# A change to a kernel

A Trainium2 kernel in Tile for eight cores. Each change is traced through the code before it is run; then its result is given, and at the end why.

## The inputs

From the reference program:

~~~python
kernel_name = 'mk_seq_postln_d1_jaxref_r4_756a73'
~~~

The reference program's inputs, by name, type and shape, before any split over the cores:

~~~text
L0_attn_batch: bfloat16 [16, 1024, 256]
L0_attn_W_qkv: bfloat16 [256, 768]
L0_attn_u_qkv: bfloat16 [768]
L0_attn_sigma_qkv: bfloat16 [1]
L0_attn_W_proj: bfloat16 [256, 256]
L0_attn_u_proj: bfloat16 [256]
L0_attn_sigma_proj: bfloat16 [1]
L0_ffn_weight_fp8: bfloat16 [256, 256]
L0_ffn_bias: bfloat16 [256]
L0_ffn_input_scale: bfloat16 [1]
L0_ffn_weight_scale: bfloat16 [1]
~~~

## The kernel

This version passes the check below. Parts that the changes do not touch are left out, as marked.

~~~python
import numpy as np
import concourse.bass as bass
from concourse.kernels.custom_comms.mesh import tile_mesh_allgather_device
from concourse import mybir
from concourse.libnrt import PhysicalAddress, get_dma_mask_from_physical, logical_to_physical_core_id
F32 = mybir.dt.float32
BF16 = mybir.dt.bfloat16
I32 = mybir.dt.int32
ALU = mybir.AluOpType
ACTF = mybir.ActivationFunctionType
P = 128
D = 256
HEADS = 16
SEQ = 1024
NB = 2
NT = SEQ // P
EPS = 1e-5
CHUNKS = [(0, 0, 4), (1, 0, 4), (0, 4, 4), (1, 4, 2), (1, 6, 1), (1, 7, 1)]
CAPS = (1, 2, 2)
PEW = "pe"
TAIL_PRI = {"last": 0, "guard": 1}
PELAT = 1.2
DVE_AHEAD = 0.9
def input_shard_spec():
    return {"L0_attn_batch": (("core_a", "core_b", "hbm"), None, None)}
def chunk_units(supers, qt0, nqt):
    stream = []
    for si, sup in enumerate(supers):
        pairs = [(g, a) for g, sh in sup for a in (4 * sh, 4 * sh + 2)]
        tails = []
        for g, a in pairs:
            for j in range(nqt):
                rest = [[("F", si, (g, a + e), qt0 + j, qt0 + q) for q in range(j + 1, nqt)] for e in range(2)]
                d = [("D", si, (g, a), qt0 + j)]
                stream += rest[0] + rest[1] + d if j == 1 and nqt == 4 else d + rest[0] + rest[1]
                tails.append(((g, a), qt0 + j))
        stream += [("T", si, tails[i:i + 2]) for i in range(0, len(tails), 2)]
        stream += [("F", si, (g, a + e), kt, qt0 + j) for g, a in pairs for e in range(2) for kt in range(qt0)
                   for j in range(nqt)]
    return [stream[c:c + 4] for c in range(0, len(stream), 4)]
def kernel(tc, ins, outs):
    nc = tc.nc
# ... lines 43 to 49 left out
    with contextlib.ExitStack() as st:
        cpool = st.enter_context(tc.tile_pool(name="const", bufs=1))
        work = st.enter_context(tc.tile_pool(name="work", bufs=2))
        ppool = st.enter_context(tc.tile_pool(name="pp", bufs=9))
        spsum = st.enter_context(tc.tile_pool(name="spsum", bufs=1, space=bass.MemoryType.PSUM))
        mpsum = st.enter_context(tc.tile_pool(name="mpsum", bufs=3, space=bass.MemoryType.PSUM))
        xs = cpool.tile([P, NB * NT, D], BF16, name="xs")
        ident = cpool.tile([P, P], BF16, name="ident")
        par = cpool.tile([P, 8], F32, name="par")
        wqkv = cpool.tile([P, 2, 3 * D], BF16, name="wqkv")
        uq = cpool.tile([1, 3 * D], BF16, name="uq")
        wp = cpool.tile([P, 2, D], BF16, name="wp")
        up = cpool.tile([P, D], BF16, name="up")
        wf = cpool.tile([P, 2, D], BF16, name="wf")
        bias = cpool.tile([P, D], BF16, name="bias")
        scal = cpool.tile([P, 4], BF16, name="scal")
# ... lines 66 to 76 left out
        zero = cpool.tile([P, 512], BF16, name="zero")
        nc.vector.memset(zero[:], 0.0)
        warm = cpool.tile([P, 1], F32, name="warm")
        nc.vector.memset(warm[:], 0.0)
        nc.scalar.activation(warm[:], warm[:], ACTF.Exp)
        ones = cpool.tile([P, P], F32, name="ones")
        nc.vector.memset(ones[:], 1.0)
        nc.sync.dma_start(out=xs[:, 8:12, :], in_=xsrc[:, 8:12, :])
        kA = cpool.tile([P, 4, 2, NB * SEQ], BF16, name="kA")
        kD = cpool.tile([P, 4, 2, NB * NT, 4, 64], BF16, name="kD")
        kAz = kA[:].rearrange("p a g t -> p (a g) t")
        kDz = kD[:].rearrange("p a g (n t) x w -> p (a g) n (t x w)", t=2)
        def clear_k(blk):
            nc.sync.dma_start(out=kAz[:, :, blk * 512:(blk + 1) * 512],
                              in_=zero[:].unsqueeze(1).to_broadcast([P, 8, 512]))
            for n in range(2):
                nc.sync.dma_start(out=kDz[:, :, 2 * blk + n, :], in_=zero[:].unsqueeze(1).to_broadcast([P, 8, 512]))
        def k_full(g, a, t):
            if a % 2 == 0:
                return kA[:, a // 2, g, t * P:(t + 1) * P]
            return kD[:, a // 2, g, t, 1:3, :].rearrange("p x w -> p (x w)")
        ones_b = cpool.tile([1, P], BF16, name="ones_b")
# ... lines 99 to 108 left out
        flags = cpool.tile([P, 8, 1], F32, name="flags")
        recs = cpool.tile([P, NB * NT * HEADS], F32, name="recs")
        rec_pos = [0]
        half = cpool.tile([P, 4], F32, name="half")
        nc.gpsimd.memset(half[:], 0.5)
        mhalf = cpool.tile([P, 4], F32, name="mhalf")
        nc.gpsimd.memset(mhalf[:], -0.5)
        xTs = {}
        def new_xT(blk):
            xTs[blk] = work.tile([P, 2, 512], BF16, tag="xT", name="xT")
        new_xT(0)
        qT = cpool.tile([P, 2, NB * SEQ], BF16, name="qT")
        v17 = cpool.tile([P, NB * NT, 2, 8, 17], BF16, name="v17")
        vlo = [cpool.tile([P, 4, 2, 8, 17], BF16, name=f"vlo{i}") for i in range(2)]
        vhi = [cpool.tile([P, 4, 2, 8, 17], BF16, name=f"vhi{i}") for i in range(2)]
# ... lines 124 to 127 left out
        tri = cpool.tile([P, 64], BF16, name="tri")
        nc.gpsimd.memset(tri[:], 1.0)
        for lo in (0, 64):
            nc.gpsimd.affine_select(out=tri[lo:lo + 64], in_=tri[lo:lo + 64], pattern=[[1, 64]], compare_op=ALU.is_ge,
                                    fill=0.0, base=0, channel_multiplier=-1)
        def split_v(blk):
            ts = slice(4 * blk, 4 * blk + 4)
            for dst, lo, o in ((vlo[blk // 2], 0, (0, 64)), (vhi[blk // 2], 64, (64, 0))):
                for r in range(2):
                    nc.sync.dma_start(out=dst[o[r]:o[r] + 64, :, r], in_=v17[lo:lo + 64, ts, r])
        osb = xs
        every = [nc.dram_tensor(f"every{ci}", [P, 7, c[2], D], BF16) for ci, c in enumerate(CHUNKS)]
        def sigma(w, u, ncols, nm, pool, tag, act):
            wu = cpool.tile([P, 2], F32, name=f"wu_{nm}")
            for c in (1, 0):
                junk = work.tile([P, 3 * D], BF16, tag="junk", name="junk", bufs=1)
# ... lines 144 to 146 left out
            wub = cpool.tile([P, 2], BF16, name=f"wub_{nm}")
# ... lines 148 to 150 left out
            ps = pool.tile([P, 512], F32, tag=tag, name="sig_ps")
# ... lines 152 to 156 left out
            sq = cpool.tile([P, 2], F32, name=f"sq_{nm}")
            rsb = cpool.tile([P, 8], F32, name=f"rsb_{nm}")
# ... lines 159 to 169 left out
            tot = pool.tile([P, 512], F32, tag=tag, name="sig_tot")
            nc.tensor.matmul(tot[:, 0:2], lhsT=ones[:], rhs=sq[:], start=True, stop=True)
            yield PEW
            r = cpool.tile([P, 1], F32, name=f"r_{nm}")
# ... lines 174 to 176 left out
            ratio = cpool.tile([P, 1], F32, name=f"ratio_{nm}")
# ... lines 178 to 181 left out
        def k_mm(blk, g, pool, tag):
            kp = pool.tile([P, 512], F32, tag=tag, name="k_ps")
            for h in range(2):
                nc.tensor.matmul(kp[:], lhsT=wqkv[:, h, D + g * P:D + (g + 1) * P], rhs=xTs[blk][:, h, :],
                                 start=(h == 0), stop=(h == 1))
            kf = work.tile([P, 512], BF16, tag="kf", name="kf")
            return kp, kf
        def k_mask(blk, g, kf, which):
            tok = slice(blk * 512, (blk + 1) * 512)
            ts = slice(blk * 4, blk * 4 + 4)
            for a in which:
                for o, i in k_dst(a, g, tok, ts, slice(0, P), kf):
                    nc.vector.tensor_scalar(o, i, par[:, a:a + 1], None, op0=ALU.mult)
        def k_dst(a, g, tok, ts, ps, kf):
            if a % 2 == 0:
                yield kD[ps, a // 2, g, ts, 0:4:3, :], kf[ps, :].rearrange("p (t x w) -> p t x w", x=2, w=64)
                yield kA[ps, a // 2, g, tok], kf[ps, :]
            else:
                yield kD[ps, a // 2, g, ts, 1:3, :].rearrange("p t x w -> p t (x w)"), kf[ps, :].rearrange("p (t w) -> p t w", w=P)
        def q_mm(blk, g, pool, tag):
            qp = pool.tile([P, 512], F32, tag=tag, name="q_ps")
            for h in range(2):
                nc.tensor.matmul(qp[:], lhsT=wqkv[:, h, g * P:(g + 1) * P], rhs=xTs[blk][:, h, :],
                                 start=(h == 0), stop=(h == 1))
            return qp
        def q_ev(blk, g, qp):
            tok = slice(blk * 512, (blk + 1) * 512)
            nc.vector.tensor_scalar(qT[:, g, tok], qp[:], qsc[:], None, op0=ALU.mult)
        def v_part(blk, tt, pool, tag, act):
            t0 = blk * 4
            vp = pool.tile([P, 2, D], F32, tag=tag, name="v_ps")
            for t in range(2):
                a = (tt * 2 + t) * P
                for h in range(2):
                    nc.tensor.matmul(vp[:, t, :], lhsT=xTs[blk][:, h, a:a + P], rhs=wqkv[:, h, 2 * D:3 * D],
                                     start=(h == 0), stop=(h == 1))
            yield PEW
            vv = vp[:].rearrange("p t (i r e) -> p t r i e", r=2, e=16)
            for t in range(2):
                nc.vector.tensor_copy(v17[:, t0 + tt * 2 + t, :, :, 0:16], vv[:, t])
            if tt == 1:
                split_v(blk)
            yield (2.0 if blk == 3 else -1.0), 0.7, True
        hooks = {}
        def mask_gen(blk, g, kf):
            for a in range(0, 8, 2):
                k_mask(blk, g, kf, (a, a + 1))
                yield 0, 0.8
        def kq_gen(blk, g):
            kp, kf = k_mm(blk, g, mpsum, "m")
            yield PEW
            nc.vector.tensor_copy(kf[:], kp[:])
            if blk in (1, 3):
                tok = slice(blk * 512, (blk + 1) * 512)
                for a in range(8):
                    for o, i in k_dst(a, g, tok, slice(blk * 4, blk * 4 + 4), slice(16 * a, 16 * a + 16), kf):
                        if len(i.shape) == 4:
                            for y_ in range(2):
                                nc.sync.dma_start(out=o[:, :, y_, :], in_=i[:, :, y_, :])
                        else:
                            nc.sync.dma_start(out=o, in_=i)
            else:
                hooks["spawn"](f"mask{blk}_{g}", mask_gen(blk, g, kf))
            yield (2.0 if blk == 3 else -1.0), 0.66, True
            qp = q_mm(blk, g, mpsum, "m")
            yield PEW
            q_ev(blk, g, qp)
            yield (2.0 if blk == 3 else -1.0), 0.66, True
        def qkv_gen(blk):
            t0 = blk * 4
            new_xT(blk)
            tp = mpsum.tile([P, 2, 512], BF16, tag="m", name="xt_ps")
            for h in range(2):
                for t in range(4):
                    nc.tensor.transpose(tp[:, h, t * P:(t + 1) * P], xs[:, t0 + t, h * P:(h + 1) * P], ident[:])
            yield PEW
            for h in range(2):
                nc.vector.tensor_copy(xTs[blk][:, h, :], tp[:, h, :])
            yield 0.2, 1.2, True
            for g in range(2):
                yield from kq_gen(blk, g)
        def v_gen(blk):
            for tt in range(2):
                yield from v_part(blk, tt, mpsum, "m", False)
        M_ALL = {mybir.EngineType.PE, mybir.EngineType.Activation, mybir.EngineType.DVE, mybir.EngineType.SP}
        order = st.enter_context(tc.manual_schedule(engines=M_ALL))
        ub = spsum.tile([P, 2, 512], F32, tag="s2", name="ub")
        ub = ub[:].rearrange("p c w -> p (c w)")
        wps = mpsum.tile([P, 512], F32, tag="m", name="wps")
        ub = ub[:, 0:3 * D]
        def keep_warm(ps, n, cols):
            for _ in range(n):
                nc.tensor.matmul(ps[:, 0:cols], lhsT=zero[:, 0:P], rhs=zero[:, 0:cols], start=True, stop=True,
                                 skip_group_check=True)
# ... lines 276 to 280 left out
        xt_a = spsum.tile([P, 2, 512], F32, tag="s1", name="xt_a")
        xt_b = spsum.tile([P, 1, 512], F32, tag="s0", name="xt_b")
        sg = sigma(wqkv, ub, 3 * D, "qkv", mpsum, "m", True)
        q0 = cpool.tile([P, 512], BF16, name="q0")
        sig2 = cpool.tile([P, 1], F32, name="sig2")
        qsc = cpool.tile([P, 1], F32, name="qsc")
# ... lines 287 to 307 left out
        def start_rest():
            nc.vector.tensor_scalar(qT[:, 0, 0:512], q0[:], qsc[:], None, op0=ALU.mult)
            k_mask(0, 0, kf0, (4, 5, 6, 7))
        def rest0():
            yield from kq_gen(0, 1)
        s12 = cpool.tile([P, 1], F32, name="s12")
        sc_f = cpool.tile([P, 4], F32, name="sc_f")
        inv_is = cpool.tile([P, 1], F32, name="inv_is")
        eps2 = cpool.tile([P, 1], F32, name="eps2")
        is2 = cpool.tile([P, 1], F32, name="is2")
        eis2 = cpool.tile([P, 1], F32, name="eis2")
        tail = [False]
        bias_z = cpool.tile([P, D], F32, name="bias_z")
        wfT = cpool.tile([P, 2, D], BF16, name="wfT")
        fsc = sc_f[:, 3:4]
        def prep():
            yield from sigma(wp, up[:], D, "proj", mpsum, "m", False)
            nc.vector.tensor_copy(sc_f[:], scal[:])
            r12 = cpool.tile([P, 1], F32, name="r12")
            root = cpool.tile([P, 1], F32, name="root12")
            nc.vector.tensor_tensor(r12[:], rat["qkv"][:], rat["proj"][:], op=ALU.mult)
            nc.gpsimd.tensor_tensor(root[:], r12[:], half[:, 0:1], op=ALU.pow)
            yield 1.8, 0.3
            nc.vector.scalar_tensor_tensor(out=s12[:], in0=root[:], scalar=sc_f[:, 0:1], in1=sc_f[:, 1:2], op0=ALU.mult, op1=ALU.mult)
            ais = cpool.tile([P, 1], F32, name="ais")
            nc.vector.scalar_tensor_tensor(out=ais[:], in0=sc_f[:, 2:3], scalar=-1.0, in1=sc_f[:, 2:3], op0=ALU.mult, op1=ALU.max)
            nc.vector.reciprocal(inv_is[:], ais[:])
            nc.vector.tensor_tensor(is2[:], ais[:], ais[:], op=ALU.mult)
            nc.vector.tensor_scalar(eis2[:], is2[:], EPS, None, op0=ALU.mult)
            nc.vector.scalar_tensor_tensor(out=eps2[:], in0=inv_is[:], scalar=EPS, in1=inv_is[:], op0=ALU.mult, op1=ALU.mult)
            nc.vector.tensor_scalar(bias_z[:], bias[:], inv_is[:], None, op0=ALU.mult)
            yield 0.2, 1.0, True
            wft_ps = mpsum.tile([P, 2, D], BF16, tag="m", name="wft_ps")
            for i in range(2):
                for o in range(2):
                    nc.tensor.transpose(wft_ps[:, i, o * P:(o + 1) * P], wf[:, o, i * P:(i + 1) * P], ident[:])
            yield PEW
            nc.vector.tensor_copy(wfT[:], wft_ps[:])
            yield 0.2, 0.4
        class Chunk:
            pass
        def make_chunk(ci, b, qt0, nqt):
            ch = Chunk()
            ch.ci, ch.b, ch.qt0, ch.nqt = ci, b, qt0, nqt
            ch.attn = work.tile([P, 4, D], BF16, tag="attn", name="attn", bufs=4)
            hgs = [(0, 0), (0, 1), (1, 0), (1, 1)]
            per = {1: 2, 2: 2, 3: 2, 4: 1}[nqt]
            ch.supers = [hgs[i:i + per] for i in range(0, 4, per)]
            ch.units = []
            ch.avt = {}
            ch.left = {}
            ch.units = chunk_units(ch.supers, qt0, nqt)
            for u in ch.units:
                for blk in u:
                    ch.left[blk[1]] = ch.left.get(blk[1], 0) + 1
            return ch
# ... lines 364 to 367 left out
        def emit_qk(G):
            ch = G.ch
            G.s_ps = spsum.tile([P, G.cap, 512], F32, tag="s%d" % G.slot, name="s_ps")
            def qcols(g, c0, n):
                return q0[:, c0:c0 + n] if G.raw else qT[:, g, c0:c0 + n]
            for i, u in enumerate(G.us):
                segs = []
                for c, blk in enumerate(u):
                    if blk[0] == "F":
                        _, _, (g, a), kt, qt = blk
                        key = (g, a, kt)
                        if segs and segs[-1][0] == key and segs[-1][1] + segs[-1][2] == qt:
                            segs[-1][2] += 1
                        else:
                            segs.append([key, qt, 1, c])
                    else:
                        segs.append([blk, None, None, c])
                for key, qlo, nq, c in segs:
                    o = G.s_ps[:, i, c * P:]
                    if qlo is not None:
                        g, a, kt = key
                        nc.tensor.matmul(o[:, 0:nq * P], lhsT=k_full(g, a, ch.b * NT + kt),
                                         rhs=qcols(g, ch.b * SEQ + qlo * P, nq * P), start=True, stop=True)
                    elif key[0] == "D":
                        _, _, (g, a), t = key
                        tok = ch.b * SEQ + t * P
                        lhsT = kD[:, a // 2, g, ch.b * NT + t, 0:2, :].rearrange("p x w -> p (x w)")
                        nc.tensor.matmul(o[:, 0:P], lhsT=lhsT, rhs=qcols(g, tok, P), start=True, stop=True)
                    else:
                        for x, ((g, a), t) in enumerate(key[2]):
                            tok = ch.b * SEQ + t * P + 64
                            lhsT = kD[:, a // 2, g, ch.b * NT + t, 2:4, :].rearrange("p x w -> p (x w)")
                            nc.tensor.matmul(o[:, 64 * x:64 * x + 64], lhsT=lhsT, rhs=qcols(g, tok, 64),
                                             start=True, stop=True)
        def emit_exp(G):
            n = len(G.us)
            p_sb = ppool.tile([P, 2, 512], BF16, tag="p", name="p_sb")
# ... lines 405 to 422 left out
        def emit_av(G):
            ch = G.ch
            nqt, qt0, b = ch.nqt, ch.qt0, ch.b
            evs = []
            for i, u in enumerate(G.us):
                for c, blk in enumerate(u):
                    si = blk[1]
                    first = si not in ch.avt
                    if first:
                        ch.avt[si] = mpsum.tile([P, nqt, len(ch.supers[si]), 4, 17], F32, tag="m", name="av_ps")
                    av = ch.avt[si]
                    ch.left[si] -= 1
                    last = ch.left[si] == 0
                    p_blk = G.p_sb[:, i, c * P:(c + 1) * P]
                    if blk[0] == "F":
                        _, _, (g, a), kt, qt = blk
                        gi = ch.supers[si].index((g, a // 4))
                        nc.tensor.matmul(av[:, qt - qt0, gi, a % 4, :], lhsT=p_blk,
                                         rhs=v17[:, b * NT + kt, a % 2, 4 * g + a // 2, :],
                                         start=first, stop=last, skip_group_check=True)
                    elif blk[0] == "D":
                        _, _, (g, a), t = blk
                        gi = ch.supers[si].index((g, a // 4))
                        nc.tensor.matmul(av[:, t - qt0, gi, a % 4:a % 4 + 2, :], lhsT=p_blk,
                                         rhs=vlo[b][:, t % 4, :, 4 * g + a // 2, :],
                                         start=first, stop=last, skip_group_check=True)
                    else:
                        for x, ((g, a), t) in enumerate(blk[2]):
                            gi = ch.supers[si].index((g, a // 4))
                            nc.tensor.matmul(av[64:128, t - qt0, gi, a % 4:a % 4 + 2, :],
                                             lhsT=p_blk[:, 64 * x:64 * x + 64],
                                             rhs=vhi[b][:, t % 4, :, 4 * g + a // 2, :],
                                             start=False, stop=last and x == len(blk[2]) - 1, skip_group_check=True)
                    if last:
                        evs.append((ch, si, av))
            return evs
        def evacuate(ch, si, av):
            nqt = ch.nqt
            attn_v = ch.attn[:].rearrange("p t (g s x e) -> p t g s x e", g=2, s=2, x=4)
# ... lines 462 to 481 left out
        def post(ci, b, qt0, nqt, attn, exch=True):
            t0 = b * NT + qt0
            aT_ps = mpsum.tile([P, 2, 512], BF16, tag="m", name="aT_ps")
# ... lines 485 to 487 left out
            aT = work.tile([P, 2, 256], BF16, tag="aT", name="aT", bufs=4)
            yield PEW
            nc.vector.tensor_copy(aT[:, :, :nqt * P], aT_ps[:, :, :nqt * P])
            yield 0.2, 0.07 + 0.13 * nqt, True
            y = work.tile([P, 2, D], F32, tag="y", name="y", bufs=4)
            mv = work.tile([P, 4, 2], F32, tag="mv", name="mv", bufs=4)
            rstd = work.tile([P, 4], F32, tag="rstd", name="rstd", bufs=4)
            x1 = y
            def norm_stats(src, extra):
                bss = []
                for t in range(nqt):
                    bs = work.tile([P, 6], F32, tag="bs", name="bs", bufs=8)
                    nc.vector.bn_stats(out=bs[:], in_=src[:, t, :])
                    bss.append(bs)
                    yield 0, 0.335
                for t in range(nqt):
                    nc.vector.bn_aggr(out=mv[:, t, :], in_=bss[t][:])
                if tail[0]:
                    if extra:
                        nc.scalar.activation(rstd[:, :nqt], mv[:, :nqt, 1], ACTF.Sqrt, bias=eis2[:], scale=is2[:])
                    else:
                        nc.scalar.activation(rstd[:, :nqt], mv[:, :nqt, 1], ACTF.Sqrt, bias=eps2[:])
                    yield 0.5, 0.1
                    nc.vector.reciprocal(rstd[:, :nqt], rstd[:, :nqt])
                    return
                if extra:
                    nc.vector.tensor_scalar(rstd[:, :nqt], mv[:, :nqt, 1], EPS, is2[:], op0=ALU.add, op1=ALU.mult)
                else:
                    nc.vector.tensor_scalar(rstd[:, :nqt], mv[:, :nqt, 1], eps2[:], None, op0=ALU.add)
                nc.gpsimd.tensor_tensor(rstd[:, :nqt], rstd[:, :nqt], mhalf[:, :nqt], op=ALU.pow)
                yield 1.8, 0.45
            for tt in range(0, nqt, 2):
                n = min(2, nqt - tt)
                pj = mpsum.tile([P, 2, D], F32, tag="m", name="pj")
# ... lines 522 to 526 left out
                nc.vector.scalar_tensor_tensor(
                    out=y[:, tt:tt + n, :], in0=pj[:, :n, :], scalar=s12[:], in1=xs[:, t0 + tt:t0 + tt + n, :],
                    op0=ALU.mult, op1=ALU.add)
                yield 0, 0.13 + 0.27 * n
            yield from norm_stats(y, True)
            xq = work.tile([P, 2, D], BF16, tag="xq", name="xq", bufs=4)
            pairs = [slice(t, min(t + 2, nqt)) for t in range(0, nqt, 2)]
            mags = [work.tile([P, 2, D], F32, tag="mag", name="mag") for _ in pairs]
            rqs = [work.tile([P, 2, D], F32, tag="rq", name="rq") for _ in pairs]
# ... lines 536 to 561 left out
            qT_ps = mpsum.tile([P, 2, 512], BF16, tag="m", name="qT_ps")
            for h in range(2):
                for t in range(nqt):
                    nc.tensor.transpose(qT_ps[:, h, t * P:(t + 1) * P], xq[:, t, h * P:(h + 1) * P], ident[:])
            xqT = work.tile([P, 2, 256], BF16, tag="xqT", name="xqT", bufs=4)
            yield PEW
            nc.vector.tensor_scalar(xqT[:, :, :nqt * P], qT_ps[:, :, :nqt * P], 448.0, -448.0, op0=ALU.min, op1=ALU.max)
            yield 0.2, 0.07 + 0.13 * nqt, True
            for tt in range(0, nqt, 2):
                n = min(2, nqt - tt)
                fp = mpsum.tile([P, 2, D], F32, tag="m", name="fp")
# ... lines 573 to 588 left out
        with tc.collective(replica_groups=[list(range(8))], shared_outs=[e[:] for e in every] + [flags[:]], sems=len(CHUNKS) + 1) as cc:
            def exchange(ci, b, qt0, nqt):
                t0 = b * NT + qt0
                sl = slice(t0, t0 + nqt)
                for arm in tc.SwitchCoreId([mybir.EngineType.Pool, mybir.EngineType.SP], n=128):
# ... lines 594 to 599 left out
                    else:
                        cc.wait_entry_barrier(synchronizes=[every[ci][:]])
                        total = sum(bin(get_dma_mask_from_physical(
                            logical_to_physical_core_id(base + r, arm.node_id_4), root.phys)).count("1") for r in range(1, 8))
                        cc.wait_inc(cc.sems[ci], total, acquire=[every[ci][:]])
                        nc.sync.dma_start(out=outv[0, b, :, qt0:qt0 + nqt, :], in_=osb[:, sl, :])
                        for t in range(nqt):
# ... lines 607 to 611 left out
            now = [0.0]
            def add(name, gen, pe=True):
                ent = Ent()
                ent.gen, ent.name, ent.ready, ent.pe, ent.wait = gen, name, now[0], pe, False
                fill.append(ent)
                names[name] = ent
            def spawn(name, gen):
                add(name, gen, False)
                fill.insert(0, fill.pop())
            hooks["spawn"] = spawn
            after = {"rest0": "", "mask0": "", "mask2": "", "qkv2": "rest0", "v2": "qkv2", "qkv1": "v2", "v1": "qkv1", "prep": "v2", "qkv3": "v1", "v3": "qkv3"}
            dve = [0.0]
            evict = [0.0]
            pes = [0.0]
            def step(ent):
                try:
                    y_ = next(ent.gen)
                except StopIteration:
                    fill.remove(ent)
                    names.pop(ent.name, None)
                    dve[0] = max(dve[0], now[0]) + 0.4
                    return
                if y_ is PEW:
                    ent.wait, ent.pe, ent.ready = True, False, now[0] + (0.65 if tail[0] else PELAT)
                else:
                    dve[0] = max(dve[0], now[0]) + y_[1]
                    if ent.wait:
                        evict[0] = dve[0]
                    ent.wait = False
                    ent.ready = dve[0] + y_[0]
                    ent.pe = len(y_) > 2 and y_[2]
            def run_fill(room):
                while True:
                    busy = any(e.wait for e in fill) + len(evacs) + (evict[0] > now[0] + 0.3)
                    for ent in sorted(fill, key=lambda e: not e.wait):
                        if after.get(ent.name.split("_")[0], "prep") in names:
                            continue
                        if ent.pe:
                            if busy <= room and pes[0] >= 1 and ent.ready <= now[0] + 0.4:
                                pes[0] = 0
                                step(ent)
                                break
                        elif ent.ready <= max(now[0], dve[0]) and dve[0] < now[0] + DVE_AHEAD:
                            step(ent)
                            break
                    else:
                        return
            def drain(name):
                while name in names:
                    step(names[name])
                for nm in [n for n in names if n.startswith("mask")]:
                    while nm in names:
                        step(names[nm])
            seq = []
            for ci, (b, qt0, nqt) in enumerate(CHUNKS):
                chunks[ci] = ch = make_chunk(ci, b, qt0, nqt)
                for u in ch.units:
                    if seq and seq[-1].ch is ch and len(seq[-1].us) < seq[-1].cap:
                        seq[-1].us.append(u)
                    else:
                        G = Grp()
# ... lines 673 to 676 left out
            for G in seq:
                G.starts = any((G.ch.ci, blk[1]) != last_si for u in G.us for blk in u)
                last_si = (G.ch.ci, G.us[-1][-1][1])
            need = {1: "qkv2", 2: "qkv1", 3: "qkv3"}
            def qk(i):
                if i >= len(seq):
                    return
                G = seq[i]
                if G is not seq[0] and G.ch is not seq[i - 1].ch and G.ch.ci in need:
                    drain(need[G.ch.ci])
                if G.ch.ci == 0 and any(blk[1] > 1 for u in G.us for blk in u):
                    drain("rest0")
                emit_qk(G)
            add("rest0", rest0())
            add("qkv2", qkv_gen(2))
            add("v2", v_gen(2))
            add("prep", prep(), False)
            add("qkv1", qkv_gen(1))
            add("v1", v_gen(1))
            add("qkv3", qkv_gen(3))
            add("v3", v_gen(3))
            AHEAD, LAG = 3, 3
            nbad = cpool.tile([P, 2], F32, name="nbad")
            mine = cpool.tile([P, 1], F32, name="mine")
            nrec = NB * NT * HEADS
            nlast = CHUNKS[-1][2] * HEADS
            def guard_early():
                for i, lo, hi in ((0, 0, nrec - nlast),):
                    lim = work.tile([P, 256], F32, tag="lim", name="lim", bufs=1)
                    nc.vector.tensor_scalar(lim[:, lo:hi], recs[:, lo:hi], 1e-20, 1e20, op0=ALU.max, op1=ALU.min)
                    yield 0, 0.1
                    nc.vector.scalar_tensor_tensor(out=lim[:, lo:hi], in0=lim[:, lo:hi], scalar=1.0, in1=recs[:, lo:hi],
                                                   op0=ALU.mult, op1=ALU.not_equal, accum_out=nbad[:, i:i + 1])
                    yield 0, 0.1
            evacs = []
            def av_step(j):
                if seq[j].ch.ci in need:
                    drain(need[seq[j].ch.ci].replace("qk", ""))
                for ev in emit_av(seq[j]):
                    evacs.append([now[0] + 0.9, ev, None])
                pch = seq[j].ch
                if j + 1 < len(seq) and seq[j + 1].ch is not pch:
                    evacs[-1][2] = (pch, seq[j + 1].ch is seq[-1].ch)
            def flush(all_=False):
                while evacs and (all_ or evacs[0][0] <= now[0]):
                    _, ev, done = evacs.pop(0)
                    dve[0] = max(dve[0], now[0]) + evacuate(*ev)
                    if done:
                        pch, near_end = done
                        for o in range(0, pch.nqt, 2):
                            gen = post(pch.ci, pch.b, pch.qt0 + o, min(2, pch.nqt - o), pch.attn[:, o:, :], o + 2 >= pch.nqt)
                            add(f"post{pch.ci}_{o}", gen)
                            fill[-1].ready = dve[0] + 0.2
                        if near_end:
                            add("guard0", guard_early(), False)
# ... lines 732 to 738 left out
            for i, G in enumerate(seq):
# ... lines 740 to 742 left out
                if i in (1, 2):
                    for _ in v_part(0, i - 1, mpsum, "m", False):
                        pass
                    if i == 2:
                        clear_k(1)
                        clear_k(3)
                flush()
                while i >= 6 and avp <= i - (LAG if seq[avp].diag or seq[avp].ch.ci < 3 else 1):
                    av_step(avp)
                    avp += 1
                if i >= len(seq) - 2:
                    if i == len(seq) - 2:
                        tail_ps = spsum.tile([P, seq[i - 1].cap, 512], F32, tag="s%d" % seq[i - 1].slot, name="tail_ps")
                    keep_warm(tail_ps[:, 0, :], 4, 256)
                if i > 1:
                    pes[0] += len(G.us) / (1.5 if "qkv1" in names else 2.5)
                    nxt = seq[avp:avp + 2]
                    run_fill(1 if not any(g.starts for g in nxt) else 0)
            for j in range(avp, len(seq)):
                av_step(j)
            flush(True)
            tail[0] = True
            def guard():
                for i, lo, hi in ((1, nrec - nlast, nrec),):
                    lim = work.tile([P, 256], F32, tag="lim", name="lim", bufs=1)
# ... lines 768 to 772 left out
                fps = mpsum.tile([P, 512], F32, tag="m", name="flag_ps")
# ... lines 774 to 777 left out
                cc.remote_dma_broadcast_einops(flags[:], mine[:], remote_sem=cc.sems[len(CHUNKS)], repeat="R p f -> S p R f")
                cc.wait_inc(cc.sems[len(CHUNKS)], 16, acquire=[flags[:]])
                yield 0, 0.1
            nc.scalar.activation(warm[:], ones[:, 0:1], ACTF.Sqrt)
# ... lines 782 to 787 left out
            while fill:
                order_ = sorted(fill, key=lambda e: TAIL_PRI.get(e.name, 2))
                ent = next((e for e in order_ if e.ready <= dve[0]), None)
                if ent is not order_[0] and ent is not None and not ent.pe and order_[0].ready < dve[0] + 0.2:
                    ent = None
                if ent is None:
                    dve[0] = min(e.ready for e in order_ if e.ready > dve[0])
# ... lines 795 to 801 left out
            fsum = cpool.tile([P, 1], F32, name="fsum")
            flag = cpool.tile([P, 1], I32, name="flag")
            nc.vector.tensor_reduce(fsum[:], flags[:, :, 0], axis=mybir.AxisListType.X, op=ALU.add)
            nc.vector.tensor_scalar(flag[:], fsum[:], 0.0, 1.0, op0=ALU.add, op1=ALU.min)
        def careful():
            tail[0] = False
            nc.sync.dma_start(out=xs[:], in_=xsrc[:, :, :])
            neg = cpool.tile([P, P], F32, name="neg")
# ... lines 810 to 812 left out
            for b in range(NB):
                for qt0 in (0, 4):
                    attn = work.tile([P, 4, D], BF16, tag="attn", name="attn", bufs=4)
                    for j in range(4):
# ... lines 817 to 819 left out
                        for h in range(HEADS):
                            g, a = h // 8, h % 8
                            sp = spsum.tile([P, 2, 512], F32, tag="s1", name="sp")
# ... lines 823 to 832 left out
                            mx = work.tile([P, 1], F32, tag="mx", name="mx")
                            nc.vector.tensor_reduce(mx[:], sf[:, 0:n], axis=mybir.AxisListType.X, op=ALU.max)
                            nc.vector.tensor_scalar(mx[:], mx[:], -1.0, None, op0=ALU.mult)
                            pr = ppool.tile([P, 2, 512], BF16, tag="p", name="pr")
                            pf = pr[:].rearrange("p c w -> p (c w)")
                            nc.scalar.activation(pf[:, 0:n], sf[:, 0:n], ACTF.Exp, bias=mx[:])
                            pt = spsum.tile([P, 8, P], BF16, tag="s0", name="pt")
                            for k in range(qt + 1):
                                nc.tensor.transpose(pt[:, k, :], pf[:, k * P:(k + 1) * P], ident[:])
                            pts = ppool.tile([P, 8, P], BF16, tag="p", name="pts")
                            nc.vector.tensor_copy(pts[:, 0:qt + 1, :], pt[:, 0:qt + 1, :])
                            ov = mpsum.tile([P, 512], F32, tag="m", name="ov")
# ... lines 845 to 847 left out
                            rc = work.tile([P, 1], F32, tag="rc", name="rc")
# ... lines 849 to 854 left out
        with tc.If(bad > 0):
            careful()
            all_o = nc.dram_tensor("all_o", [8, P, NB * NT, D], BF16)
            my_o = nc.dram_tensor("my_o", [P, NB * NT, D], BF16)
# ... lines 859 to 864 left out
~~~

## The check

Each version is built for the chip and then run in the instruction-level simulator with its race detector on. The run must end, and the outputs must be finite and agree with the reference within bounds. A version can fail by a data race, a semaphore race, a deadlock, NaN or inf, wrong values, a read of memory that it has not written, or a refusal by the build. The simulator fills memory that was never written with NaN and refuses most reads of bytes that still belong to an earlier tile. Tile gives a tile its slot at its first write; tiles of one tag take their slots in the order in which the code first writes them, while other ready work may be reordered; a deadlock over slots is found when the kernel is built.

## Change 1, to the kernel above

~~~diff
--- before.py
+++ after.py
@@ -15,7 +15,7 @@
 NB = 2
 NT = SEQ // P
 EPS = 1e-5
-CHUNKS = [(0, 0, 4), (1, 0, 4), (0, 4, 4), (1, 4, 2), (1, 6, 1), (1, 7, 1)]
+CHUNKS = [(0, 0, 4), (0, 4, 4), (1, 0, 4), (1, 4, 2), (1, 6, 1), (1, 7, 1)]
 CAPS = (1, 2, 2)
 PEW = "pe"
 TAIL_PRI = {"last": 0, "guard": 1}
@@ -27,16 +27,16 @@
     stream = []
     for si, sup in enumerate(supers):
         pairs = [(g, a) for g, sh in sup for a in (4 * sh, 4 * sh + 2)]
+        stream += [("F", si, (g, a + e), kt, qt0 + j) for g, a in pairs for e in range(2) for kt in range(qt0)
+                   for j in range(nqt)]
         tails = []
         for g, a in pairs:
             for j in range(nqt):
-                rest = [[("F", si, (g, a + e), qt0 + j, qt0 + q) for q in range(j + 1, nqt)] for e in range(2)]
+                rest = [("F", si, (g, a + e), qt0 + j, qt0 + q) for e in range(2) for q in range(j + 1, nqt)]
                 d = [("D", si, (g, a), qt0 + j)]
-                stream += rest[0] + rest[1] + d if j == 1 and nqt == 4 else d + rest[0] + rest[1]
+                stream += rest + d if j == 1 and nqt == 4 else d + rest
                 tails.append(((g, a), qt0 + j))
         stream += [("T", si, tails[i:i + 2]) for i in range(0, len(tails), 2)]
-        stream += [("F", si, (g, a + e), kt, qt0 + j) for g, a in pairs for e in range(2) for kt in range(qt0)
-                   for j in range(nqt)]
     return [stream[c:c + 4] for c in range(0, len(stream), 4)]
 def kernel(tc, ins, outs):
     nc = tc.nc
@@ -132,8 +132,11 @@
                                     fill=0.0, base=0, channel_multiplier=-1)
         def split_v(blk):
             ts = slice(4 * blk, 4 * blk + 4)
-            for dst, lo, o in ((vlo[blk // 2], 0, (0, 64)), (vhi[blk // 2], 64, (64, 0))):
+            for dst, lo, o in ((vlo[blk % 2], 0, (0, 64)), (vhi[blk % 2], 64, (64, 0))):
                 for r in range(2):
+                    if blk == 0 and o[r] == lo:
+                        nc.vector.tensor_copy(dst[lo:lo + 64, :, r], v17[lo:lo + 64, ts, r])
+                        continue
                     nc.sync.dma_start(out=dst[o[r]:o[r] + 64, :, r], in_=v17[lo:lo + 64, ts, r])
         osb = xs
         every = [nc.dram_tensor(f"every{ci}", [P, 7, c[2], D], BF16) for ci, c in enumerate(CHUNKS)]
@@ -221,17 +224,19 @@
                 nc.vector.tensor_copy(v17[:, t0 + tt * 2 + t, :, :, 0:16], vv[:, t])
             if tt == 1:
                 split_v(blk)
-            yield (2.0 if blk == 3 else -1.0), 0.7, True
+                if blk < 2:
+                    clear_k(blk + 2)
+            yield (2.0 if blk > 1 else -1.0), 0.7, True
         hooks = {}
         def mask_gen(blk, g, kf):
             for a in range(0, 8, 2):
                 k_mask(blk, g, kf, (a, a + 1))
                 yield 0, 0.8
-        def kq_gen(blk, g):
+        def k_gen(blk, g):
             kp, kf = k_mm(blk, g, mpsum, "m")
             yield PEW
             nc.vector.tensor_copy(kf[:], kp[:])
-            if blk in (1, 3):
+            if blk > 1:
                 tok = slice(blk * 512, (blk + 1) * 512)
                 for a in range(8):
                     for o, i in k_dst(a, g, tok, slice(blk * 4, blk * 4 + 4), slice(16 * a, 16 * a + 16), kf):
@@ -242,12 +247,13 @@
                             nc.sync.dma_start(out=o, in_=i)
             else:
                 hooks["spawn"](f"mask{blk}_{g}", mask_gen(blk, g, kf))
-            yield (2.0 if blk == 3 else -1.0), 0.66, True
+            yield (2.0 if blk > 1 else -1.0), 0.66, True
+        def q_part(blk, g):
             qp = q_mm(blk, g, mpsum, "m")
             yield PEW
             q_ev(blk, g, qp)
-            yield (2.0 if blk == 3 else -1.0), 0.66, True
-        def qkv_gen(blk):
+            yield (2.0 if blk > 1 else -1.0), 0.66, True
+        def q_gen(blk):
             t0 = blk * 4
             new_xT(blk)
             tp = mpsum.tile([P, 2, 512], BF16, tag="m", name="xt_ps")
@@ -259,7 +265,7 @@
                 nc.vector.tensor_copy(xTs[blk][:, h, :], tp[:, h, :])
             yield 0.2, 1.2, True
             for g in range(2):
-                yield from kq_gen(blk, g)
+                yield from q_part(blk, g)
         def v_gen(blk):
             for tt in range(2):
                 yield from v_part(blk, tt, mpsum, "m", False)
@@ -309,7 +315,8 @@
             nc.vector.tensor_scalar(qT[:, 0, 0:512], q0[:], qsc[:], None, op0=ALU.mult)
             k_mask(0, 0, kf0, (4, 5, 6, 7))
         def rest0():
-            yield from kq_gen(0, 1)
+            yield from k_gen(0, 1)
+            yield from q_part(0, 1)
         s12 = cpool.tile([P, 1], F32, name="s12")
         sc_f = cpool.tile([P, 4], F32, name="sc_f")
         inv_is = cpool.tile([P, 1], F32, name="inv_is")
@@ -444,14 +451,14 @@
                         _, _, (g, a), t = blk
                         gi = ch.supers[si].index((g, a // 4))
                         nc.tensor.matmul(av[:, t - qt0, gi, a % 4:a % 4 + 2, :], lhsT=p_blk,
-                                         rhs=vlo[b][:, t % 4, :, 4 * g + a // 2, :],
+                                         rhs=vlo[t // 4][:, t % 4, :, 4 * g + a // 2, :],
                                          start=first, stop=last, skip_group_check=True)
                     else:
                         for x, ((g, a), t) in enumerate(blk[2]):
                             gi = ch.supers[si].index((g, a // 4))
                             nc.tensor.matmul(av[64:128, t - qt0, gi, a % 4:a % 4 + 2, :],
                                              lhsT=p_blk[:, 64 * x:64 * x + 64],
-                                             rhs=vhi[b][:, t % 4, :, 4 * g + a // 2, :],
+                                             rhs=vhi[t // 4][:, t % 4, :, 4 * g + a // 2, :],
                                              start=False, stop=last and x == len(blk[2]) - 1, skip_group_check=True)
                     if last:
                         evs.append((ch, si, av))
@@ -619,7 +626,13 @@
                 add(name, gen, False)
                 fill.insert(0, fill.pop())
             hooks["spawn"] = spawn
-            after = {"rest0": "", "mask0": "", "mask2": "", "qkv2": "rest0", "v2": "qkv2", "qkv1": "v2", "v1": "qkv1", "prep": "v2", "qkv3": "v1", "v3": "qkv3"}
+            chain = ["rest0", "q1", "k1_0", "v1", "k1_1", "prep", "q2", "k2_0", "k2_1", "v2", "q3", "k3_0", "k3_1", "v3"]
+            def blocked(name):
+                if name.startswith("mask"):
+                    return False
+                if name in chain:
+                    return any(n in names for n in chain[:chain.index(name)])
+                return "prep" in names
             dve = [0.0]
             evict = [0.0]
             pes = [0.0]
@@ -644,7 +657,7 @@
                 while True:
                     busy = any(e.wait for e in fill) + len(evacs) + (evict[0] > now[0] + 0.3)
                     for ent in sorted(fill, key=lambda e: not e.wait):
-                        if after.get(ent.name.split("_")[0], "prep") in names:
+                        if blocked(ent.name):
                             continue
                         if ent.pe:
                             if busy <= room and pes[0] >= 1 and ent.ready <= now[0] + 0.4:
@@ -657,11 +670,38 @@
                     else:
                         return
             def drain(name):
+                if name in chain:
+                    if name not in names:
+                        return
+                    for n in chain[:chain.index(name)]:
+                        while n in names:
+                            step(names[n])
                 while name in names:
                     step(names[name])
                 for nm in [n for n in names if n.startswith("mask")]:
                     while nm in names:
                         step(names[nm])
+            def blk_of(ch, t):
+                return 2 * ch.b + t // 4
+            def drain_qk(G):
+                for u in G.us:
+                    for blk in u:
+                        if blk[0] == "T":
+                            (g, a), t = blk[2][0]
+                            kt = qt = t
+                        else:
+                            g, kt, qt = blk[2][0], blk[3], blk[-1]
+                        if G.ch.ci == 0:
+                            if g == 1:
+                                drain("rest0")
+                        else:
+                            drain("q%d" % blk_of(G.ch, qt))
+                            drain("k%d_%d" % (blk_of(G.ch, kt), g))
+            def drain_av(G):
+                for u in G.us:
+                    for blk in u:
+                        t = blk[2][0][1] if blk[0] == "T" else blk[3]
+                        drain("v%d" % blk_of(G.ch, t))
             seq = []
             for ci, (b, qt0, nqt) in enumerate(CHUNKS):
                 chunks[ci] = ch = make_chunk(ci, b, qt0, nqt)
@@ -677,24 +717,18 @@
             for G in seq:
                 G.starts = any((G.ch.ci, blk[1]) != last_si for u in G.us for blk in u)
                 last_si = (G.ch.ci, G.us[-1][-1][1])
-            need = {1: "qkv2", 2: "qkv1", 3: "qkv3"}
             def qk(i):
-                if i >= len(seq):
-                    return
-                G = seq[i]
-                if G is not seq[0] and G.ch is not seq[i - 1].ch and G.ch.ci in need:
-                    drain(need[G.ch.ci])
-                if G.ch.ci == 0 and any(blk[1] > 1 for u in G.us for blk in u):
-                    drain("rest0")
-                emit_qk(G)
+                if i < len(seq):
+                    drain_qk(seq[i])
+                    emit_qk(seq[i])
             add("rest0", rest0())
-            add("qkv2", qkv_gen(2))
-            add("v2", v_gen(2))
+            for blk in (1, 2, 3):
+                add(f"q{blk}", q_gen(blk))
+                for g in range(2):
+                    add(f"k{blk}_{g}", k_gen(blk, g))
+                add(f"v{blk}", v_gen(blk))
             add("prep", prep(), False)
-            add("qkv1", qkv_gen(1))
-            add("v1", v_gen(1))
-            add("qkv3", qkv_gen(3))
-            add("v3", v_gen(3))
+            fill.sort(key=lambda e: chain.index(e.name))
             AHEAD, LAG = 3, 3
             nbad = cpool.tile([P, 2], F32, name="nbad")
             mine = cpool.tile([P, 1], F32, name="mine")
@@ -710,8 +744,7 @@
                     yield 0, 0.1
             evacs = []
             def av_step(j):
-                if seq[j].ch.ci in need:
-                    drain(need[seq[j].ch.ci].replace("qk", ""))
+                drain_av(seq[j])
                 for ev in emit_av(seq[j]):
                     evacs.append([now[0] + 0.9, ev, None])
                 pch = seq[j].ch
@@ -743,9 +776,6 @@
                 if i in (1, 2):
                     for _ in v_part(0, i - 1, mpsum, "m", False):
                         pass
-                    if i == 2:
-                        clear_k(1)
-                        clear_k(3)
                 flush()
                 while i >= 6 and avp <= i - (LAG if seq[avp].diag or seq[avp].ch.ci < 3 else 1):
                     av_step(avp)
@@ -755,7 +785,7 @@
                         tail_ps = spsum.tile([P, seq[i - 1].cap, 512], F32, tag="s%d" % seq[i - 1].slot, name="tail_ps")
                     keep_warm(tail_ps[:, 0, :], 4, 256)
                 if i > 1:
-                    pes[0] += len(G.us) / (1.5 if "qkv1" in names else 2.5)
+                    pes[0] += len(G.us) / (1.5 if "k1_1" in names else 2.5)
                     nxt = seq[avp:avp + 2]
                     run_fill(1 if not any(g.starts for g in nxt) else 0)
             for j in range(avp, len(seq)):
~~~

### Trace

1. Hunks, in order.
- - `CHUNKS`: chunks 1 and 2 swap; both sizes stay 4, so `every[ci]` shapes stay; `cc.sems[ci]` counts stay too.
- `chunk_units`: off-diagonal F blocks move ahead of D, F, T; `rest` is flattened.
- `split_v`: `vlo`/`vhi` indexed by `blk % 2`; block 0 gets two VectorE copies in place of two DMAs.
- `v_part`: `clear_k(blk + 2)` for blk 0 and 1.
- `k_gen`/`q_part`/`q_gen`: split of the old generators; scatter by DMA for blocks 2, 3, masks for 0, 1.
- `emit_av`: `vlo[t // 4]`, `vhi[t // 4]`.
- `chain`, `blocked`, `drain`, `drain_qk`, `drain_av`: new emission order.
- Loop: old `clear_k` calls removed; credit test uses `k1_1`.

2. Stream order. For chunk 1 (0,4,4) each super has 2 pairs × 2 heads × 4 kt × 4 q = 64 F blocks, then 32 D/F, then 4 T: 100 blocks, 25 units. The first F has `start=first`, which clears the written-bits of the bank; the tile is 4·1·4·17·4 = 1088 bytes, one bank. The other columns find clear bits and overwrite, then add, as the Trainium skill's PSUM page states. D writes two heads onto columns F already holds and adds if the bit is set. T writes `av[64:128, ...]` with `start=False`, after its D in the stream. The stop now falls on a T block, `last and x == len(blk[2]) - 1`. The counter `ch.left` counts every block whatever the order, so the evacuation still follows the last.

3. Do F runs still merge? In chunk 1 one unit is kt fixed, qt 4..7: one segment, 512 columns, one bank. For chunk 3 (nqt 2) a unit holds two kt with two q each: two segments of 256. For nqt 1, four segments of 128. All fit.

4. K bytes of block 1. Formerly cleared and scattered, now masked: `k_dst` with `slice(0, P)` writes kD x = 0,3 and kA for even a, and kD x = 1,2 for odd a. `k_full` reads kA for even a and kD 1:3 for odd; D reads 0:2, T reads 2:4. Every byte read is written by the masks, so no clear is needed. Block 2, now scattered in 16-partition slices, needs zeros first: `v_part(0, 1)` at i = 2 reaches `split_v(0)` then `clear_k(2)`, long before `k2_0`. `clear_k(3)` sits in `v1`, before `k3_0` in `chain`. Write-after-write on these bytes is tracked by the framework.

5. The V halves. Block 0: for `vlo[0]`, lo = 0, o = (0, 64): r = 0 is a copy of partitions 0..63 to 0..63; r = 1 stays a DMA. For `vhi[0]`, lo = 64, o = (64, 0): r = 0 copies 64..127 in place. Shapes are [64, 4, 8, 17] on both sides, one SBUF input, same start partition, legal for VectorE. The setup of the untouched halves lies in left-out lines.

6. Are `vlo` bytes overwritten early? Block 2 reuses `vlo[0]` of chunk 0, and block 3 reuses `vlo[1]` of chunk 1. Nothing explicit ties `v3` to the end of chunk 1, so only pacing does. Chunk 0 has 36 units, about 22 groups at caps 1, 2, 2; chunk 1 has 100 units, 60 groups, ending near i = 82. After `k1_1`, credits grow 0.8 or 0.4 a group and reset at each PE step. Before `split_v(3)` there are about 14 PE steps up to `k1_1`, a few in prep, 11 for block 2 and 10 for block 3. Block 2 and 3 steps also carry `ready = dve + 2.0` and 1.2 for PEW, so each matmul step costs four to five groups. That puts `v2` near i = 74 and `v3` past i = 100, after the last AV of chunk 1. The drains do not hurry it: chunk 2's drains stop at `v2`, and chunk 3's `drain("q3")` stops before `v3`. `v2` is well after chunk 0's AV. The margin is an estimate, since the clock lines are left out.

7. `drain` now has `if name not in names: return`, which skips the mask loop. Could a QK read `kA` before a pending mask has been emitted? By hand: `rest0` issues k at i = 2, copies at i = 4, spawns `mask0_1` and issues q, with two of four mask steps emitted by then. Group 11 is the first with g = 1, and with `AHEAD` 3 its QK comes near i = 8, where `drain("rest0")` would return at once if `rest0` had been popped.

8. Two things stand against that. Super 2 needs heads 0..3 only, the first two mask steps. More firmly, `drain_av` on chunk 0 calls `drain("v0")`; "v0" is not in `chain`, so control falls through to the loop `for nm in [n for n in names if n.startswith("mask")]` and empties every mask. AV steps run from i = 6 on. Chunk 1's off-diagonal F blocks have kt < 4, so they also call `drain("v0")`, and `mask1_0` and `mask1_1` are emptied ahead of the diagonal QK 16 units later.

9. Tag `kf`, two slots: kf0, block 0 g1, `k1_0`, `k1_1`, `k2_0`. The copy for `k1_1` needs the masks of block 0 g1 emitted earlier on VectorE. Step 8 empties them from i = 6, and `k1_1` comes after q1, k1_0 and v1 in `chain`. A single drain spanning both would be a deadlock risk, but chunk 1 calls `drain("q1")` first, which ends with the mask loop when it does work.

10. Tag `xT`, two slots. Block 2 takes block 0's slot: its readers in the loop are `rest0` and `v_part(0, ...)`, all earlier. Block 3 takes block 1's: `k1_1` precedes `q2` in `chain`, and `k2_*`, `v2` precede `q3`, so no reader of an older block comes after the newer first write.

11. Tag "m", three slots. A drain in mid-super adds one tile to a live `av` and perhaps a post or a pending evacuation. With av, one waiting post and the drained tile that is three; a fourth needs, for instance, a pending `evacs` entry together with a waiting post, which `busy <= room` mostly prevents. A residual possibility, not shown to occur.

12. Indices of `drain_qk`: F gives kt = `blk[3]`, qt = `blk[-1]`; D gives t for both; T takes its first tail. Tails paired in one block share g and the 4-tile block, so the first suffices. `fill.sort` meets only names in `chain`, since no mask has been spawned then.

13. Forecast. No certain fault appears. The riskiest new access is the QK read of masked K after an early return, closed by the fall-through of `drain("v0")`; the pacing of `v3` over `vlo[1]` and the slots of "m" remain as lesser doubts. A pass is expected.

Verdict before the run: it passes the check (chance of passing: 77 in 100).

### Result

The version deadlocked.

~~~text
concourse.bass_interp.DeadlockException: Deadlock detected!
Tile y_3208 (needed by I-3224, InstTensorScalarPtr from kernel.py::534) is waiting for a slot of tag 'y' (without tag= or offset=, a tile's tag is its name) of pool 'work' (bufs=4); all of that tag's slots are held by y_2407, y_2768, y_2930, y_2970.
If the tiles on a line above must be live at the same time, raise bufs= for their tag or give some of them another tag.
Core 0, ins I-3244, InstTensorScalarPtr from kernel.py::591 deadlocked waiting for instruction I-3224, InstTensorScalarPtr from kernel.py::534 to start in instruction I-3244
Core 0, ins I-3245, InstTensorScalarPtr from kernel.py::591 deadlocked waiting for instruction I-3244, InstTensorScalarPtr from kernel.py::591 to start in instruction I-3245
Core 0, ins I-3280, InstTensorTensor from kernel.py::560 deadlocked waiting for instruction I-3245, InstTensorScalarPtr from kernel.py::591 to start in instruction I-3280
Core 0, ins I-3281, InstTensorTensor from kernel.py::564 deadlocked waiting for instruction I-3280, InstTensorTensor from kernel.py::560 to complete in instruction I-3281
Core 0, ins I-3297, InstTensorTensor from kernel.py::567 deadlocked waiting for instruction I-3280, InstTensorTensor from kernel.py::560 to complete in instruction I-3297
Core 0, ins I-3297, InstTensorTensor from kernel.py::567 deadlocked waiting for instruction I-3281, InstTensorTensor from kernel.py::564 to start in instruction I-3297
Core 0, ins I-3307, InstReciprocal from kernel.py::477 deadlocked waiting for instruction I-3297, InstTensorTensor from kernel.py::567 to start in instruction I-3307
Core 0, ins I-3308, InstTensorTensor from kernel.py::478 deadlocked waiting for instruction I-3307, InstReciprocal from kernel.py::477 to complete in instruction I-3308
Core 0, ins I-3313, InstTensorTensor from kernel.py::567 deadlocked waiting for instruction I-3280, InstTensorTensor from kernel.py::560 to complete in instruction I-3313
[cut]
~~~

## Trying a fix

The cut message says that `y_3208`, first written by I-3224 at line 534, has no slot: `y_2407`, `y_2768`, `y_2930` and `y_2970` hold all four. I-3244 at line 591, likely the end of an older `post`, waits behind I-3224 on VectorE, so the release stands behind the request. Every `post` owns one `y`; chunks 0 to 2 start two each, the others one, nine in all. The reordered `chain` moved `prep`, which holds all posts, behind `k1_1`, and keeps block 2 and 3 work ahead of them for `pes` credit. Nothing counts started posts. A repair must refuse a fifth start until one post ends, in `run_fill` and the tail loop; more buffers need scarce SBUF. Step 6's unenforced pacing of `v3` over `vlo[1]` gets an explicit order too.

~~~diff
--- before.py
+++ after.py
@@ -628,5 +628,19 @@
             hooks["spawn"] = spawn
             chain = ["rest0", "q1", "k1_0", "v1", "k1_1", "prep", "q2", "k2_0", "k2_1", "v2", "q3", "k3_0", "k3_1", "v3"]
+            waiting, running = [], []
+            def tracked(gen):
+                def body():
+                    waiting.remove(g)
+                    running.append(g)
+                    yield from gen
+                    running.remove(g)
+                g = body()
+                waiting.append(g)
+                return g
+            def held(ent):
+                return ent.gen in waiting and len(running) >= 4
             def blocked(name):
+                if name in ("v2", "v3") and seq[avp].ch.ci < int(name[1]) - 1:
+                    return True
                 if name.startswith("mask"):
                     return False
@@ -658,5 +672,5 @@
                     busy = any(e.wait for e in fill) + len(evacs) + (evict[0] > now[0] + 0.3)
                     for ent in sorted(fill, key=lambda e: not e.wait):
-                        if blocked(ent.name):
+                        if blocked(ent.name) or held(ent):
                             continue
                         if ent.pe:
@@ -759,5 +773,5 @@
                         for o in range(0, pch.nqt, 2):
                             gen = post(pch.ci, pch.b, pch.qt0 + o, min(2, pch.nqt - o), pch.attn[:, o:, :], o + 2 >= pch.nqt)
-                            add(f"post{pch.ci}_{o}", gen)
+                            add(f"post{pch.ci}_{o}", tracked(gen))
                             fill[-1].ready = dve[0] + 0.2
                         if near_end:
@@ -817,5 +831,5 @@
             idle = [1, 5, 1]
             while fill:
-                order_ = sorted(fill, key=lambda e: TAIL_PRI.get(e.name, 2))
+                order_ = sorted((e for e in fill if not held(e)), key=lambda e: TAIL_PRI.get(e.name, 2))
                 ent = next((e for e in order_ if e.ready <= dve[0]), None)
                 if ent is not order_[0] and ent is not None and not ent.pe and order_[0].ready < dve[0] + 0.2:
~~~

At most four of the posts added in `flush` are then open in emission order, matching four slots of `y`, `aT`, `mv`, `rstd`, `xq` and `xqT`, and eight of `bs`. Held posts keep `attn` alive, but four started posts already cover chunks 0 and 1, so chunks 4 and 5 find slots. The tail always has a running post to step. Tags `mag` and `rq` have two slots and `m` three; an interleaving there could be a second deadlock that this one hid. A pass is more likely than not. Chance of passing: 66 in 100.

The patched version passed the check.

The pass shows that the cap on started posts and the `v2`/`v3` hold together end the deadlock. By the code the cap alone keeps a fifth of the posts added in `flush` from writing `y`; the hold can also leave PE turns to the posts, and the two were not run apart. The patched version was not run on a chip. It gives up a fifth overlapping post. The `v2`/`v3` hold keeps early emission off `vlo` and `vhi`, but no run tested it alone, nor showed it to be needed. "more buffers need scarce SBUF" is unproven: the total was not added up, and no larger `bufs` for `y` was tried.

## Why change 1 failed

A slot is taken at a tile's first write, and under a fixed engine order its release must not stand behind the write that asks for it. The check's text and the message give this rule. Here the new order let a fifth `post` write `y` while four tiles were still held. That I-3244 ends one of the older posts is inferred, because line 591 lies in a left-out part. The passing kernel had the same `bufs=4` and no cap either: only its pacing protected it, with the two 36-unit chunks first and the 100-unit chunk after them.

On a chip. The build stops while the instructions are being ordered, so no program exists and nothing reaches a chip.

The trace in hindsight. No step counted the `work` tags of `post`. Step 11 came nearest, but it took tag "m" alone and said that `busy <= room` mostly prevents a pile-up. That test gates only PE steps. A post that has written `y` and waits for its next PE turn counts for nothing in it.

Step 6 already held the clue. It noted that credits reset at each PE step, found four to five groups per matmul step once the `ready` delays are added, and counted 11 PE steps for block 2 and 10 for block 3 up to `split_v(3)`. Those entries come before the posts in `fill` and compete for the same credits. The counts recount correctly.

The swap also puts 36-unit chunk 2 right after 100-unit chunk 1. Their two posts each, with `post3_0`, would make five `y` tiles against `bufs=4`. The message does not show which five met; this is one possible set. Step 13's "No certain fault appears" rested on the omitted count.

Step 6 also left `v3` over `vlo[1]` to an estimate. The patched version puts an explicit condition there, so its pass does not show whether the pacing alone would have held.

To carry over. When a change reorders or repaces generators emitted under a fixed manual order, count for every tag allocated inside them how many tiles can have been written without reaching their last use, and check that the emission order itself, or a line that caps the number, keeps it at or below `bufs`.
